# A change to a kernel

A Trainium2 kernel in raw Bass. Each change is traced through the code before it is run; then its result is given, and at the end why.

## The inputs

The reference program's inputs, by name, type and shape:

~~~text
x: float32 [50000, 128]
src: int32 [25000]
dst: int32 [25000]
edge_type_8: int32 [25000]
L0_gnn_W: float32 [128, 128]
L0_gnn_att_src: float32 [1, 4, 32]
L0_gnn_att_dst: float32 [1, 4, 32]
L1_gnn_basis: float32 [3, 4, 128, 128]
L1_gnn_comb: float32 [3, 8, 4]
L1_gnn_w_loop: float32 [3, 128, 128]
L1_gnn_bias: float32 [3, 128]
~~~

## The kernel

This version passes the check below. Parts that the changes do not touch are left out, as marked.

~~~python
import numpy as np
import concourse.bass as bass
from concourse import mybir
from contextlib import ExitStack
N, D, E = 50000, 128, 25000
HEADS, HD = 4, 32
REL, BASES, LAYERS = 8, 4, 3
P = 128
TE = P - 1
G = 3
UG = 2 * G
TURNS = -(-E // (TE * UG))
NT = TURNS * UG
SLOTS = NT * P
J = 4
UNIT = P * J
UNITS = -(-N // UNIT)
LAST_UNIT = N - UNIT
NODE_TURNS = UNITS // 2
BLOCKS = -(-NT // 32)
PLACE_COLS = -(-N // P)
NO_EDGE, NO_SEGMENT = N, N + 1
SKIP = 65536
BIG = 1.0e30
EPS = 1e-5
SLOPE = 0.2
W0 = D + 2 * HEADS
SEG = 2 * D + HEADS
CONSTS = 18
assert UNITS % 2 == 0 and NT * TE >= E
class Order:
    def __init__(self, eng, sem):
        self.eng, self.sem, self.base, self.k = eng, sem, 0, 0
    def mark(self, ins):
        ins.then_inc(self.sem, 1)
        self.k += 1
    def wait(self):
        self.eng.wait_ge(self.sem, self.base + self.k)
def turns(eng, body, n, order=None):
    start = 0
    if order:
        start, order.k, order.base = order.base + order.k, 0, order.base + order.k
    body(0)
    per = order.k if order else 0
    with eng.Fori(1, n - 1) as i:
        if order:
            order.base, order.k = start + i * per, 0
        body(i)
    if order:
        order.base, order.k = start + (n - 1) * per, 0
    body(n - 1)
def wait(eng, sem, value):
    if not (isinstance(value, int) and value <= 0):
        eng.wait_ge(sem, value)
def program(nc, x, src, dst_cols, col_dst, next_dst, dst_gather, etype, scan_dst, tile_ends, consts, W, att,
            basis, comb, w_loop, bias, out):
    fp32, i32 = mybir.dt.float32, mybir.dt.int32
    ALU, ACT, AX = mybir.AluOpType, mybir.ActivationFunctionType, mybir.AxisListType
    with ExitStack() as ctx:
        def sb(name, shape, dt=fp32):
            return ctx.enter_context(nc.sbuf_tensor(name, shape, dt))
        def sem(name):
            return ctx.enter_context(nc.semaphore(name))
        def dram(name, shape, dt=fp32):
            return nc.dram_tensor(name, shape, dt, kind="Internal").ap()
# ... lines 66 to 72 left out
        wl = sb("wl", [P, LAYERS, D])
        basis_sb = sb("basis_sb", [P, LAYERS, BASES * D])
        bias_row = sb("bias_row", [P, LAYERS, D])
# ... lines 76 to 78 left out
        banks = ctx.enter_context(nc.psum_tensor("banks", [P, 8, 512], fp32))
        psum = [banks[:, b, :] for b in range(8)]
        s_const = sem("s_const")
        s_order = sem("s_order")
# ... lines 83 to 130 left out
        place_init = sb("place_init", [P, PLACE_COLS], i32)
        comb_bc = sb("comb_bc", [P, LAYERS, REL, BASES])
        coef = sb("coef", [P, LAYERS, NT, BASES])
        pool_idx = [sb(f"pool_idx{u}", [P, 2 * G], i32) for u in range(2)]
        pool_val = [sb(f"pool_val{u}", [P, G], i32) for u in range(2)]
        headsel = sb("headsel", [P, P])
        tilesel = sb("tilesel", [P, 32])
        logit = sb("logit", [P, BLOCKS * 32 * HEADS])
# ... lines 139 to 149 left out
        ahT = [sb(f"ahT{u}", [P, 2 * G, P]) for u in range(2)]
        e0 = [sb(f"e0{u}", [P, 2, G, W0]) for u in range(2)]
        col_i = [sb(f"col_i{u}", [P, G, P], i32) for u in range(2)]
        same = [sb(f"same{u}", [P, G, P]) for u in range(2)]
        l0 = [sb(f"l0{u}", [P, G, 3 * D]) for u in range(2)]
        msg0 = [sb(f"msg0{u}", [P, G, SEG]) for u in range(2)]
        den, rden, pself = (sb(n_, [P, G, HEADS]) for n_ in ("den", "rden", "pself"))
        t_nbr, t_own = sb("t_nbr", [P, G, D]), sb("t_own", [P, G, D])
        x1e = [sb(f"x1e{u}", [P, G, D]) for u in range(2)]
        hdst = [sb(f"hdst{u}", [P, G, D]) for u in range(2)]
        hnew = [sb(f"hnew{u}", [P, G, D]) for u in range(2)]
        hsrc = [sb(f"hsrc{u}", [P, G, D]) for u in range(2)]
        pairT = [sb(f"pairT{k}", [P, 2 * P]) for k in range(3)]
        msg = [sb(f"msg{k}", [P, D]) for k in range(2)]
        zsum = sb("zsum", [P, G, D])
        s_pool = sem("s_pool")
        s_iota = sem("s_iota")
# ... lines 167 to 179 left out
        b_st = [sem(f"b_st{u}") for u in range(2)]
        b_plain, b_msg, b_carry, b_seg, b_x1, b_var, b_std, b_rs, b_h = (sem("b_" + n_) for n_ in
            ("plain", "msg", "carry", "seg", "x1", "var", "std", "rs", "h"))
        e_ld = [sem(f"e_ld{u}") for u in range(2)]
        e_x1 = [sem(f"e_x1{u}") for u in range(2)]
        e_hs = [sem(f"e_hs{u}") for u in range(2)]
        e_st = [sem(f"e_st{u}") for u in range(2)]
        e_sc = [sem(f"e_sc{u}") for u in range(2)]
        e_t, e_ct, e_y, e_msg, e_carry, e_seg, e_out = (sem("e_" + n_) for n_ in
            ("t", "ct", "y", "msg", "carry", "seg", "out"))
        block = ctx.enter_context(nc.Block())
        def slot_rows(table, g, first=0, lo=0, hi=None):
            t = table[bass.ds(first + g * (G * P), G * P), lo:hi] if hi else table[bass.ds(first + g * (G * P), G * P), :]
            return t.rearrange("(j p) f -> p j f", p=P)
        def heads(ap):
            return ap.rearrange("p g (h d) -> p g h d", h=HEADS)
        def per_head(ap):
            return ap.unsqueeze(3).broadcast_to([P, G, HEADS, HD])
        def unit_rows(table, u):
            first = u * UNIT if not (isinstance(u, int) and u == UNITS - 1) else LAST_UNIT
            return table[bass.ds(first, UNIT), :].rearrange("(p j) f -> p j f", j=J)
        def phase_end(eng, k):
            eng.drain().then_inc(s_phase, 1)
            eng.wait_ge(s_phase, 4 * k)
        def ln_small(dve, order, n, s_std, std_count, s_var, s_rs):
# ... lines 205 to 213 left out
            nc.vector.scalar_tensor_tensor(out=var, in0=sq, scalar=D / 4.0, in1=m2, op0=ALU.mult,
                                           op1=ALU.add).then_inc(s_var, 1)
        def ln_scale(dve, order, n, s_std, std_count, s_rs):
            dve.wait_ge(s_std, std_count)
            order.mark(nc.vector.reciprocal(rstd[:, 0:n], std[:, 0:n]))
            order.wait()
            nc.vector.scalar_tensor_tensor(out=shift[:, 0:n], in0=lnt[:, 0, 0:n], scalar=-0.5, in1=rstd[:, 0:n],
                                           op0=ALU.mult, op1=ALU.mult).then_inc(s_rs, 1)
        def node_stream(eng, body_of, order=None):
            body_of(0, 0, 0, None, None, None)
            def body(i):
                for v in range(2):
                    u = 2 * i + v
                    more = not (isinstance(u, int) and u + 1 >= UNITS)
                    body_of(u + 1 if more else None, 1 - v, i + v, u, v, i)
            turns(eng, body, NODE_TURNS, order)
        @block.sync
        def _(sp):
# ... lines 232 to 247 left out
            def load(u, v, k):
                if not (isinstance(u, int) and u < 2):
                    sp.wait_ge(n_x1, u - 1)
                sp.dma_start(xn[v][:, :, :], unit_rows(x, u)).then_inc(n_x[v], 16)
            def store(u, v, i):
                last = isinstance(u, int) and u == UNITS - 1
                if last:
                    for k in range(4):
                        sp.wait_ge(n_st[k][1 - v], 16 * (i + 1))
                for k, (ready, rows, table) in enumerate(((n_h0, h0n, h_tab[0]), (n_rows[0], h1n, h_tab[1]),
                                                          (n_rows[1], h2n, h_tab[2]), (n_out, on, out))):
                    sp.wait_ge(ready, u + 1)
                    sp.dma_start(unit_rows(table, u), rows[v][:, :, :]).then_inc(n_st[k][v], 16)
            load(0, 0, 0)
            def body(i):
                for v in range(2):
                    u = 2 * i + v
                    if not (isinstance(u, int) and u + 1 >= UNITS):
                        load(u + 1, 1 - v, i)
                    store(u, v, i)
# ... lines 268 to 272 left out
            def a_load(g, u):
                wait(sp, a_same, g - 1)
                sp.dma_start(col_i[u][:, :, :].rearrange("p j c -> p (j c)"),
                             col_dst.rearrange("t c -> (t c)")[bass.ds(g * (G * P), G * P)].partition_broadcast(P))\
                    .then_inc(a_col[u], 16)
            def a_body(i):
                for u in range(2):
# ... lines 280 to 282 left out
                    sp.wait_ge(a_same, g + 1)
                    sp.dma_start(slot_rows(same_tab, g), same[u][:, :, :]).then_inc(a_st[u], 16)
                    sp.wait_ge(a_e0, g + 1)
                    for k in range(2):
# ... lines 287 to 293 left out
            def b_load(g, u):
                wait(sp, b_x1, g - 1)
                sp.dma_start(l0[u][:, :, :], slot_rows(l0_tab, g)).then_inc(b_ld[u], 16)
                sp.dma_start(same[u][:, :, :], slot_rows(same_tab, g)).then_inc(b_ld[u], 16)
            def b_body(i):
                for u in range(2):
                    g = 2 * i + u
                    if not (isinstance(g, int) and g + 1 >= 2 * TURNS):
                        b_load(g + 1, 1 - u)
                    sp.wait_ge(b_x1, g + 1)
                    sp.dma_start(slot_rows(x1_tab, g), x1e[u][:, :, :]).then_inc(b_st[u], 16)
                    sp.wait_ge(b_h, g + 1)
                    sp.dma_start(slot_rows(h_tab[0], g, N), hnew[u][:, :, :]).then_inc(b_st[u], 16)
            b_load(0, 0)
            turns(sp, b_body, TURNS)
            for u in range(2):
                sp.wait_ge(b_st[u], 32 * TURNS)
            phase_end(sp, 3)
            for l in range(LAYERS):
                def e_load(g, u, l=l):
                    wait(sp, e_out, 2 * TURNS * l + g - 1)
                    sp.dma_start(hdst[u][:, :, :], slot_rows(h_tab[l], g, N)).then_inc(e_ld[u], 16)
                    sp.dma_start(same[u][:, :, :], slot_rows(same_tab, g)).then_inc(e_ld[u], 16)
                    if l == LAYERS - 1:
                        sp.dma_start(x1e[u][:, :, :], slot_rows(x1_tab, g)).then_inc(e_x1[u], 16)
                def e_body(i, l=l):
                    for u in range(2):
                        g = 2 * i + u
                        if not (isinstance(g, int) and g + 1 >= 2 * TURNS):
                            e_load(g + 1, 1 - u)
                        if l < LAYERS - 1:
                            sp.wait_ge(e_out, 2 * TURNS * l + g + 1)
                            sp.dma_start(slot_rows(h_tab[l + 1], g, N), hnew[u][:, :, :]).then_inc(e_st[u], 16)
                e_load(0, 0)
                turns(sp, e_body, TURNS)
                if l < LAYERS - 1:
                    for u in range(2):
                        sp.wait_ge(e_st[u], 16 * TURNS * (l + 1))
                phase_end(sp, 4 + l)
        @block.gpsimd
        def _(pool):
            order = Order(pool, p_copy)
            def pool_wait(s, value):
                if isinstance(value, int) and value <= 0:
                    return
                pool.wait_ge(s, value)
                pool.sem_inc(s_pool, 1)
            def copies(u, g, *pairs):
                for to, table in pairs:
                    ins = nc.gpsimd.tensor_copy(to, table[:, bass.ds(g * G, G)])
                    order.mark(ins)
                pool_wait(p_copy, order.base + order.k)
            nc.gpsimd.iota(place_init[:, :], [[1, PLACE_COLS]], base=0, channel_multiplier=PLACE_COLS).then_inc(s_iota, 1)
            nc.gpsimd.iota(slot_row[:, :], [[P, NT]], base=N, channel_multiplier=1).then_inc(s_iota, 1)
            pool.wait_ge(s_iota, 2)
            pool.dma_start(place_tab.rearrange("(p c) o -> p (c o)", p=P), place_init[:, :]).then_inc(s_tab, 16)
            pool.wait_ge(s_tab, 16)
            pool.wait_ge(s_idx, 1)
            def scatter_place(i):
                for u in range(2):
                    pool_wait(p_sc[u], 16 * G * i)
                    copies(u, 2 * i + u, (pool_idx[u][:, 0:G], last_idx), (pool_val[u][:, :], slot_row))
                    for j in range(G):
                        nc.gpsimd.indirect_dma_start(
                            out=place_tab, out_offset=bass.IndirectOffsetOnAxis(ap=pool_idx[u][:, j:j + 1], axis=0),
                            in_=pool_val[u][:, j:j + 1], in_offset=None, bounds_check=N - 1, oob_is_err=False).then_inc(p_sc[u], 16)
            turns(pool, scatter_place, TURNS, order)
            for u in range(2):
                pool.wait_ge(p_sc[u], 16 * G * TURNS)
            def gather_place(i):
                for u in range(2):
                    g = 2 * i + u
                    copies(u, g, (pool_idx[u][:, 0:G], src_i))
                    for j in range(G):
                        nc.gpsimd.indirect_dma_start(
                            out=pool_val[u][:, j:j + 1], out_offset=None, in_=place_tab,
                            in_offset=bass.IndirectOffsetOnAxis(ap=pool_idx[u][:, j:j + 1], axis=0)).then_inc(p_ga[u], 16)
                for u in range(2):
                    pool_wait(p_ga[u], 16 * G * (i + 1))
                    order.mark(nc.gpsimd.tensor_copy(src_row[:, bass.ds((2 * i + u) * G, G)], pool_val[u][:, :]))
            turns(pool, gather_place, TURNS, order)
            def gather_x(i):
                for u in range(2):
                    g = 2 * i + u
                    pool_wait(a_st[u], 64 * i)
                    copies(u, g, (pool_idx[u][:, 0:G], src_i), (pool_idx[u][:, G:2 * G], dstg_i))
                    for k in range(2):
# ... lines 381 to 386 left out
            for l in range(LAYERS):
                pool.wait_ge(s_phase, 4 * (3 + l))
                def gather_h(g, u, l=l):
                    pool_wait(e_t, NT * l + G * (g - 1))
                    copies(u, g, (pool_idx[u][:, 0:G], src_row))
                    for j in range(G):
                        nc.gpsimd.indirect_dma_start(
                            out=hsrc[u][:, j, :], out_offset=None, in_=h_tab[l],
                            in_offset=bass.IndirectOffsetOnAxis(ap=pool_idx[u][:, j:j + 1], axis=0)).then_inc(e_hs[u], 16)
                def layer_turn(i, l=l):
                    for u in range(2):
                        g = 2 * i + u
                        if not (isinstance(g, int) and g + 1 >= 2 * TURNS):
                            gather_h(g + 1, 1 - u)
                        if l == LAYERS - 1:
                            pool_wait(e_sc[u], 16 * G * i)
                            copies(u, g, (pool_val[u][:, :], last_idx))
                            pool_wait(e_out, 2 * TURNS * l + g + 1)
                            for j in range(G):
                                nc.gpsimd.indirect_dma_start(
                                    out=out, out_offset=bass.IndirectOffsetOnAxis(ap=pool_val[u][:, j:j + 1], axis=0),
                                    in_=hnew[u][:, j, :], in_offset=None, bounds_check=N - 1, oob_is_err=False).then_inc(e_sc[u], 16)
                gather_h(0, 0)
                turns(pool, layer_turn, TURNS, order)
            for u in range(2):
                pool.wait_ge(e_sc[u], 16 * G * TURNS)
        @block.scalar
        def _(act):
            act.wait_ge(s_setup, 1)
            def relu_rows(out_rows, in_rows, n):
                for j in range(n):
                    last = nc.scalar.activation(out_rows[:, j, :], in_rows[:, j, :], ACT.Relu,
                                                bias=shift[:, j:j + 1], scale=rstd[:, j:j + 1])
                return last
            def root(s_var, count, s_std, n):
                act.wait_ge(s_var, count)
                nc.scalar.activation(std[:, 0:n], lnt[:, 4, 0:n], ACT.Sqrt, bias=eps[:, :], scale=1.0 / D).then_inc(s_std, 1)
            def first(u, v, i, step):
                if step == 0:
                    root(n_var1, u + 1, n_std1, J)
# ... lines 427 to 429 left out
                elif step == 2:
                    act.wait_ge(n_t, u + 1)
                    nc.scalar.copy(hnT[:, :], psum[1][:, :]).then_inc(n_ht, 1)
                elif step == 3:
                    root(n_var2, u + 1, n_std2, J)
# ... lines 435 to 438 left out
            def relu_bias(u, l, bank):
                act.wait_ge(n_z[l], u + 1)
                nc.scalar.activation(rT[l][:, :], psum[bank][:, :], ACT.Relu, bias=bias_col[:, l:l + 1]).then_inc(n_r[l], 1)
            def rows(u, v, i, l, bank, to):
                act.wait_ge(n_tb[l], u + 1)
                wait(act, n_st[1 + l][v], 16 * i)
                nc.scalar.copy(to[v][:, :, :].rearrange("p j f -> p (j f)"), psum[bank][:, :]).then_inc(n_rows[l], 1)
            def body_of(u1, v1, i1, u2, v2, i2):
                if u1 is not None:
                    first(u1, v1, i1, 0)
                if u2 is not None:
                    act.wait_ge(n_t0, u2 + 1)
                    nc.scalar.copy(hT[0][:, :], psum[0][:, :]).then_inc(n_h0t, 1)
                if u1 is not None:
                    first(u1, v1, i1, 1)
# ... lines 454 to 493 left out
            def plain(g, u, i):
                act.wait_ge(b_ld[u], 32 * (i + 1))
                wait(act, b_seg, G * (g - 1))
                nc.scalar.copy(msg0[u][:, :, D:2 * D], l0[u][:, :, 0:D]).then_inc(b_plain, 1)
                act.wait_ge(b_msg, g + 1)
                act.wait_ge(b_plain, g + 1)
            def carry(g, u, j):
                if j == 0 and isinstance(g, int) and g == 0:
                    held = zeros[:, :]
                else:
                    act.wait_ge(b_seg, G * g + j)
                    held = psum[(G * u + j - 1) % UG][0:1, 0:SEG]
                nc.scalar.copy(msg0[u][0:1, j, :], held).then_inc(b_carry, 1)
            def b_body(i):
                for u in range(2):
# ... lines 509 to 516 left out
                    wait(act, b_st[u], 32 * i)
                    relu_rows(hnew[u], x1e[u], G).then_inc(b_h, 1)
            plain(0, 0, 0)
            carry(0, 0, 0)
            turns(act, b_body, TURNS)
            phase_end(act, 3)
            for l in range(LAYERS):
                def turned(i, j, l=l):
                    i, j = i + j // UG, j % UG
                    if isinstance(i, int) and i >= TURNS:
                        return
                    t = NT * l + UG * i + j
                    act.wait_ge(e_t, t + 1)
                    wait(act, e_seg, t - 2)
                    nc.scalar.copy(pairT[j % 3][:, 1:], psum[j % 2][:, 1:2 * P]).then_inc(e_ct, 1)
                def e_body(i, l=l):
                    for j in range(UG):
                        turned(i, j + 2)
                        t = NT * l + UG * i + j
                        act.wait_ge(e_msg, t + 1)
                        if isinstance(i, int) and i == 0 and j == 0:
                            held = zeros[:, 0:D]
                        else:
                            act.wait_ge(e_seg, t)
                            b = (j - 1) % UG
                            held = psum[4 + b // G][0:1, (b % G) * D:(b % G + 1) * D]
                        nc.scalar.copy(msg[j % 2][0:1, :], held).then_inc(e_carry, 1)
                turned(0, 0)
                turned(0, 1)
                turns(act, e_body, TURNS)
                phase_end(act, 4 + l)
        @block.vector
        def _(dve):
# ... lines 550 to 556 left out
            last.then_inc(s_setup, 1)
            order.mark(nc.vector.tensor_tensor(repeat_f[:, :], dst_i[:, :], next_i[:, :], ALU.is_equal))
            nc.vector.memset(logit[:, :], 0.0)
            for k in range(3):
                nc.vector.memset(pairT[k][:, 0:1], 0.0)
            order.wait()
            nc.vector.scalar_tensor_tensor(out=last_idx[:, :], in0=repeat_f[:, :], scalar=float(SKIP), in1=dst_i[:, :],
                                           op0=ALU.mult, op1=ALU.add).then_inc(s_idx, 1)
            nc.vector.tensor_copy(dst_f[:, :], dst_i[:, :])
            nc.vector.tensor_copy(ends_f[:, :, 0], scan_i[:, :, P - 1])
# ... lines 567 to 584 left out
            def bn(rows, n):
                for j in range(n):
                    last = nc.vector.bn_stats(stats[:, j, :], rows[:, j, :])
                order.mark(last)
            def body_of(u1, v1, i1, u2, v2, i2):
                def add(l):
                    dve.wait_ge(n_r[l], u2 + 1)
                    nc.vector.tensor_tensor(hT[l + 1][:, :], rT[l][:, :], hT[l][:, :], ALU.add).then_inc(n_a[l], 1)
                if u1 is not None:
                    dve.wait_ge(n_x[v1], 16 * (i1 + 1))
# ... lines 595 to 700 left out
            def weigh(g, u, i):
                w = logit[:, bass.ds(g * (G * HEADS), G * HEADS)].rearrange("p (g h) -> p g h", h=HEADS)
                dve.wait_ge(b_ld[u], 32 * (i + 1))
                wait(dve, b_seg, G * (g - 1))
                nc.vector.tensor_tensor(heads(msg0[u][:, :, 0:D]), heads(l0[u][:, :, 0:D]), per_head(w), ALU.mult)
                nc.vector.tensor_copy(msg0[u][:, :, 2 * D:SEG], w).then_inc(b_msg, 1)
            def b_body(i):
                for u in range(2):
# ... lines 709 to 730 left out
                    wait(dve, b_st[u], 32 * i)
                    nc.vector.tensor_tensor(x1e[u][:, :, :], t_own[:, :, :], t_nbr[:, :, :], ALU.add).then_inc(b_x1, 1)
                    dve.wait_ge(b_x1, g + 1)
                    bn(x1e[u], G)
# ... lines 735 to 737 left out
            turns(dve, b_body, TURNS, order)
            phase_end(dve, 3)
            for l in range(LAYERS):
                def message(i, j, l=l):
                    i, j = i + j // UG, j % UG
                    if isinstance(i, int) and i >= TURNS:
                        return
                    t = NT * l + UG * i + j
                    y, m = psum[2 + j % 2], msg[j % 2]
                    dve.wait_ge(e_y, t + 1)
                    wait(dve, e_seg, t - 1)
                    for b in range(BASES):
                        c = coef[:, l, bass.ds(UG * i + j, 1), b]
                        if b == 0:
                            order.mark(nc.vector.tensor_scalar(m[:, :], y[:, 0:D], c, None, ALU.mult))
                        else:
                            order.wait()
                            ins = nc.vector.scalar_tensor_tensor(out=m[:, :], in0=y[:, b * D:(b + 1) * D], scalar=c, in1=m[:, :],
                                                                 op0=ALU.mult, op1=ALU.add)
                            if b < BASES - 1:
                                order.mark(ins)
                            else:
                                ins.then_inc(e_msg, 1)
                def e_body(i, l=l):
                    for j in range(UG):
                        message(i, j + 1)
                        if j % G == G - 1:
                            u = j // G
                            g = 2 * i + u
                            dve.wait_ge(e_seg, NT * l + G * (g + 1))
                            if not (isinstance(g, int) and g + 1 >= 2 * TURNS):
                                dve.wait_ge(e_carry, NT * l + G * (g + 1) + 1)
                            dve.wait_ge(e_ld[u], 32 * (TURNS * l + i + 1))
                            order.mark(nc.vector.tensor_tensor(
                                zsum[:, :, :], psum[4 + u][:, 0:G * D].rearrange("p (g f) -> p g f", g=G),
                                bias_row[:, l:l + 1, :].broadcast_to([P, G, D]), ALU.add))
                            order.wait()
                            if l < LAYERS - 1:
                                wait(dve, e_st[u], 16 * (TURNS * l + i))
                                to = hnew[u][:, :, :]
                            else:
                                to = zsum[:, :, :]
                            ins = nc.vector.scalar_tensor_tensor(
                                out=to.rearrange("p g f -> p (g f)"), in0=zsum[:, :, :].rearrange("p g f -> p (g f)"), scalar=0.0,
                                in1=hdst[u][:, :, :].rearrange("p g f -> p (g f)"), op0=ALU.max, op1=ALU.add)
                            if l == LAYERS - 1:
                                order.mark(ins)
                                order.wait()
                                dve.wait_ge(e_x1[u], 16 * (i + 1))
                                wait(dve, e_sc[u], 16 * G * i)
                                ins = nc.vector.tensor_tensor(hnew[u][:, :, :], zsum[:, :, :], x1e[u][:, :, :], ALU.add)
                            ins.then_inc(e_out, 1)
                message(0, 0)
                turns(dve, e_body, TURNS, order)
                phase_end(dve, 4 + l)
        @block.tensor
        def _(pe):
            pe.wait_ge(s_const, 16 * CONSTS)
            pe.wait_ge(s_setup, 2)
            nc.tensor.transpose(psum[0][:, 0:D], w_rows[:, :], ident[:, :])
            nc.tensor.matmul(psum[0][:, D:W0], w_rows[:, :], att_mat[:, :], start=True, stop=True).then_inc(s_wt, 1)
            pe.wait_ge(s_w0, 1)
            def turn(bank, blocks, n):
                for j in range(n):
                    last = nc.tensor.transpose(psum[bank][:, j * P:(j + 1) * P], blocks(j), ident[:, :])
                return last
            def body_of(u1, v1, i1, u2, v2, i2):
                def through(l, bank):
                    nc.tensor.matmul(psum[bank][:, :], wl[:, l, :], hT[l][:, :], start=True, stop=True).then_inc(n_z[l], 1)
                def back(l, bank):
                    turn(bank, lambda j: hT[l + 1][:, j * P:(j + 1) * P], J).then_inc(n_tb[l], 1)
# ... lines 809 to 873 left out
            phase_end(pe, 3)
            for l in range(LAYERS):
                def to_turn(i, j, l=l):
                    i, j = i + j // UG, j % UG
                    if isinstance(i, int) and i >= TURNS:
                        return
                    t, u = NT * l + UG * i + j, j // G
                    if j % G == 0:
                        pe.wait_ge(e_hs[u], 16 * G * (TURNS * l + i + 1))
                        pe.wait_ge(e_ld[u], 32 * (TURNS * l + i + 1))
                    wait(pe, e_ct, t - 1)
                    nc.tensor.transpose(psum[j % 2][:, 0:P], hdst[u][:, j % G, :], ident[:, :])
                    nc.tensor.transpose(psum[j % 2][:, P:2 * P], hsrc[u][:, j % G, :], ident[:, :]).then_inc(e_t, 1)
                def project(i, j, l=l):
                    i, j = i + j // UG, j % UG
                    if isinstance(i, int) and i >= TURNS:
                        return
                    t = NT * l + UG * i + j
                    pe.wait_ge(e_ct, t + 1)
                    wait(pe, e_msg, t - 1)
                    nc.tensor.matmul(psum[2 + j % 2][:, :], pairT[j % 3][:, P:2 * P], basis_sb[:, l, :], start=True, stop=True)\
                        .then_inc(e_y, 1)
                def e_body(i, l=l):
                    for j in range(UG):
                        to_turn(i, j + 2)
                        project(i, j + 1)
                        t, u = NT * l + UG * i + j, j // G
                        if j % G == 0:
                            wait(pe, e_out, 2 * TURNS * l + 2 * i + u - 1)
                        pe.wait_ge(e_carry, t + 1)
                        at = psum[4 + u][:, (j % G) * D:(j % G + 1) * D]
                        nc.tensor.matmul(at, same[u][:, j % G, :], msg[j % 2][:, :], start=True, stop=False)
                        nc.tensor.matmul(at, pairT[j % 3][:, 0:P], wl[:, l, :], start=False, stop=True).then_inc(e_seg, 1)
                to_turn(0, 0)
                to_turn(0, 1)
                project(0, 0)
                turns(pe, e_body, TURNS)
                phase_end(pe, 4 + l)
def kernel(**inputs):
    import concourse.bacc as bacc
    from concourse.bass_utils import run_bass_kernel_spmd as run
    a = {k: np.asarray(v) for k, v in inputs.items()}
    src, dst, etype = a["src"], a["dst"], a["edge_type_8"]
    def slots(edge_values, first_column, pad):
        rest = np.full(NT * TE - E, pad, np.int32)
        body = np.concatenate([edge_values.astype(np.int32), rest]).reshape(NT, TE)
        return np.concatenate([first_column.reshape(NT, 1).astype(np.int32), body], axis=1)
    zero = np.zeros(NT, np.int32)
    padded = np.concatenate([dst, np.full(NT * TE - E, NO_EDGE, np.int32)]).reshape(NT, TE)
    ends = padded[:, -1]
    before = np.concatenate([np.full(1, NO_SEGMENT, np.int32), ends[:-1]])
    follow = np.concatenate([dst[1:], np.full(1, NO_SEGMENT, np.int32)])
    dst_slots = slots(dst, before, NO_EDGE)
    all_tiles = np.concatenate([dst_slots, np.full((BLOCKS * 32 - NT, P), NO_EDGE, np.int32)])
    scan = np.repeat(all_tiles.reshape(BLOCKS, 32, 1, P), HEADS, axis=2).transpose(1, 2, 0, 3).reshape(P, BLOCKS * P)
    tile_ends = np.stack([all_tiles[:, P - 1], all_tiles[:, 1]])
    tl, hd = np.arange(P) // HEADS, np.arange(P) % HEADS
    consts = np.concatenate([
        np.eye(P), np.arange(P)[:, None] // HD == np.arange(HEADS)[None, :],
        hd[:, None] == hd[None, :], tl[:, None] == np.arange(32)[None, :]], axis=1).astype(np.float32)
    arrays = {
        "x": a["x"], "src": slots(src, zero, 0).T, "dst_cols": dst_slots.T, "col_dst": slots(dst, ends, NO_EDGE),
        "next_dst": slots(follow, before, NO_EDGE).T, "dst_gather": slots(dst, zero, 0).T,
        "etype": slots(etype, zero, 0).T, "scan_dst": scan, "tile_ends": tile_ends, "consts": consts,
        "W": a["L0_gnn_W"], "att": np.stack([a["L0_gnn_att_src"].reshape(D), a["L0_gnn_att_dst"].reshape(D)], axis=1),
        "basis": a["L1_gnn_basis"], "comb": a["L1_gnn_comb"], "w_loop": a["L1_gnn_w_loop"], "bias": a["L1_gnn_bias"],
    }
    arrays = {f"in_{k}": np.ascontiguousarray(v) for k, v in arrays.items()}
    nc = bacc.Bacc("TRN2", target_bir_lowering=False, num_devices=1)
    aps = [nc.dram_tensor(k, v.shape, mybir.dt.from_np(v.dtype), kind="ExternalInput").ap() for k, v in arrays.items()]
    aps.append(nc.dram_tensor("out", (N, D), mybir.dt.float32, kind="ExternalOutput").ap())
    program(nc, *aps)
    return run(nc, [arrays], core_ids=[0]).results[0]["out"]
~~~

## The check

Each version is built for the chip and then run in the instruction-level simulator with its race detector on. The run must end, and the outputs must be finite and agree with the reference within bounds. A version can fail by a data race, a semaphore race, a deadlock, NaN or inf, wrong values, a read of memory that it has not written, or a refusal by the build. The simulator fills memory that was never written with NaN and refuses most reads of bytes that still belong to an earlier tile. The race detector takes semaphore waits and drains, with what follows from them, as order. Queue order serves between TensorE's matmuls and transposes, except in the row-tile case below; on another engine it does not order a compute instruction's write after an earlier compute instruction's read, whatever the distance. It also counts as data races, when nothing orders them, two engines on one PSUM bank and 32-partition quadrant, reads included; two matmuls from different row tiles of one tiling mode into one bank and quadrant; and two Pool instructions in which different Q7 cores both read or both write the same 16 partitions, the cores being counted from each operand's start partition. A wait on an engine's compute instruction covers its earlier compute instructions. Most reads of SBUF or PSUM bytes last written under another tensor's name are refused, padding included.

## Change 1, to the kernel above

~~~diff
--- before.py
+++ after.py
@@ -9,8 +9,11 @@
 TE = P - 1
 G = 3
 UG = 2 * G
-TURNS = -(-E // (TE * UG))
-NT = TURNS * UG
+LG = 4 * G
+L_TURNS = -(-E // (TE * LG))
+NT = L_TURNS * LG
+TURNS = NT // UG
+SLOTS_G = 4
 SLOTS = NT * P
 J = 4
 UNIT = P * J
@@ -27,6 +30,7 @@
 W0 = D + 2 * HEADS
 SEG = 2 * D + HEADS
 CONSTS = 18
+GROUPS = NT // G
 assert UNITS % 2 == 0 and NT * TE >= E
 class Order:
     def __init__(self, eng, sem):
@@ -131,8 +135,8 @@
         place_init = sb("place_init", [P, PLACE_COLS], i32)
         comb_bc = sb("comb_bc", [P, LAYERS, REL, BASES])
         coef = sb("coef", [P, LAYERS, NT, BASES])
-        pool_idx = [sb(f"pool_idx{u}", [P, 2 * G], i32) for u in range(2)]
-        pool_val = [sb(f"pool_val{u}", [P, G], i32) for u in range(2)]
+        pool_idx = [sb(f"pool_idx{u}", [P, 2 * G], i32) for u in range(SLOTS_G)]
+        pool_val = [sb(f"pool_val{u}", [P, G], i32) for u in range(SLOTS_G)]
         headsel = sb("headsel", [P, P])
         tilesel = sb("tilesel", [P, 32])
         logit = sb("logit", [P, BLOCKS * 32 * HEADS])
@@ -150,17 +154,17 @@
         ahT = [sb(f"ahT{u}", [P, 2 * G, P]) for u in range(2)]
         e0 = [sb(f"e0{u}", [P, 2, G, W0]) for u in range(2)]
         col_i = [sb(f"col_i{u}", [P, G, P], i32) for u in range(2)]
-        same = [sb(f"same{u}", [P, G, P]) for u in range(2)]
+        same = [sb(f"same{u}", [P, G, P]) for u in range(SLOTS_G)]
         l0 = [sb(f"l0{u}", [P, G, 3 * D]) for u in range(2)]
         msg0 = [sb(f"msg0{u}", [P, G, SEG]) for u in range(2)]
         den, rden, pself = (sb(n_, [P, G, HEADS]) for n_ in ("den", "rden", "pself"))
         t_nbr, t_own = sb("t_nbr", [P, G, D]), sb("t_own", [P, G, D])
-        x1e = [sb(f"x1e{u}", [P, G, D]) for u in range(2)]
-        hdst = [sb(f"hdst{u}", [P, G, D]) for u in range(2)]
-        hnew = [sb(f"hnew{u}", [P, G, D]) for u in range(2)]
-        hsrc = [sb(f"hsrc{u}", [P, G, D]) for u in range(2)]
-        pairT = [sb(f"pairT{k}", [P, 2 * P]) for k in range(3)]
-        msg = [sb(f"msg{k}", [P, D]) for k in range(2)]
+        x1e = [sb(f"x1e{u}", [P, G, D]) for u in range(SLOTS_G)]
+        hdst = [sb(f"hdst{u}", [P, G, D]) for u in range(SLOTS_G)]
+        hnew = [sb(f"hnew{u}", [P, G, D]) for u in range(SLOTS_G)]
+        hsrc = [sb(f"hsrc{u}", [P, G, D]) for u in range(SLOTS_G)]
+        pairT = [sb(f"pairT{k}", [P, 2 * P]) for k in range(UG)]
+        msg = [sb(f"msg{k}", [P, D]) for k in range(UG)]
         zsum = sb("zsum", [P, G, D])
         s_pool = sem("s_pool")
         s_iota = sem("s_iota")
@@ -180,13 +184,15 @@
         b_st = [sem(f"b_st{u}") for u in range(2)]
         b_plain, b_msg, b_carry, b_seg, b_x1, b_var, b_std, b_rs, b_h = (sem("b_" + n_) for n_ in
             ("plain", "msg", "carry", "seg", "x1", "var", "std", "rs", "h"))
-        e_ld = [sem(f"e_ld{u}") for u in range(2)]
-        e_x1 = [sem(f"e_x1{u}") for u in range(2)]
-        e_hs = [sem(f"e_hs{u}") for u in range(2)]
-        e_st = [sem(f"e_st{u}") for u in range(2)]
-        e_sc = [sem(f"e_sc{u}") for u in range(2)]
-        e_t, e_ct, e_y, e_msg, e_carry, e_seg, e_out = (sem("e_" + n_) for n_ in
-            ("t", "ct", "y", "msg", "carry", "seg", "out"))
+        e_ld = [sem(f"e_ld{u}") for u in range(SLOTS_G)]
+        e_x1 = [sem(f"e_x1{u}") for u in range(SLOTS_G)]
+        e_hs = [sem(f"e_hs{u}") for u in range(SLOTS_G)]
+        e_st = [sem(f"e_st{u}") for u in range(SLOTS_G)]
+        e_sc = [sem(f"e_sc{u}") for u in range(SLOTS_G)]
+        e_z, e_relu = sem("e_z"), sem("e_relu")
+        e_msg1, e_msg2 = sem("e_msg1"), sem("e_msg2")
+        e_t, e_ct, e_y, e_first, e_msg, e_carry, e_seg, e_out = (sem("e_" + n_) for n_ in
+            ("t", "ct", "y", "first", "msg", "carry", "seg", "out"))
         block = ctx.enter_context(nc.Block())
         def slot_rows(table, g, first=0, lo=0, hi=None):
             t = table[bass.ds(first + g * (G * P), G * P), lo:hi] if hi else table[bass.ds(first + g * (G * P), G * P), :]
@@ -311,24 +317,25 @@
             phase_end(sp, 3)
             for l in range(LAYERS):
                 def e_load(g, u, l=l):
-                    wait(sp, e_out, 2 * TURNS * l + g - 1)
+                    wait(sp, e_out, GROUPS * l + g + 1 - SLOTS_G)
                     sp.dma_start(hdst[u][:, :, :], slot_rows(h_tab[l], g, N)).then_inc(e_ld[u], 16)
                     sp.dma_start(same[u][:, :, :], slot_rows(same_tab, g)).then_inc(e_ld[u], 16)
                     if l == LAYERS - 1:
                         sp.dma_start(x1e[u][:, :, :], slot_rows(x1_tab, g)).then_inc(e_x1[u], 16)
                 def e_body(i, l=l):
-                    for u in range(2):
-                        g = 2 * i + u
-                        if not (isinstance(g, int) and g + 1 >= 2 * TURNS):
-                            e_load(g + 1, 1 - u)
+                    for u in range(SLOTS_G):
+                        g = SLOTS_G * i + u
+                        if not (isinstance(g, int) and g + SLOTS_G - 1 >= GROUPS):
+                            e_load(g + SLOTS_G - 1, (u - 1) % SLOTS_G)
                         if l < LAYERS - 1:
-                            sp.wait_ge(e_out, 2 * TURNS * l + g + 1)
+                            sp.wait_ge(e_out, GROUPS * l + g + 1)
                             sp.dma_start(slot_rows(h_tab[l + 1], g, N), hnew[u][:, :, :]).then_inc(e_st[u], 16)
-                e_load(0, 0)
-                turns(sp, e_body, TURNS)
+                for u in range(SLOTS_G - 1):
+                    e_load(u, u)
+                turns(sp, e_body, L_TURNS)
                 if l < LAYERS - 1:
-                    for u in range(2):
-                        sp.wait_ge(e_st[u], 16 * TURNS * (l + 1))
+                    for u in range(SLOTS_G):
+                        sp.wait_ge(e_st[u], 16 * L_TURNS * (l + 1))
                 phase_end(sp, 4 + l)
         @block.gpsimd
         def _(pool):
@@ -387,29 +394,30 @@
             for l in range(LAYERS):
                 pool.wait_ge(s_phase, 4 * (3 + l))
                 def gather_h(g, u, l=l):
-                    pool_wait(e_t, NT * l + G * (g - 1))
+                    pool_wait(e_t, NT * l + G * (g + 1 - SLOTS_G))
                     copies(u, g, (pool_idx[u][:, 0:G], src_row))
                     for j in range(G):
                         nc.gpsimd.indirect_dma_start(
                             out=hsrc[u][:, j, :], out_offset=None, in_=h_tab[l],
                             in_offset=bass.IndirectOffsetOnAxis(ap=pool_idx[u][:, j:j + 1], axis=0)).then_inc(e_hs[u], 16)
                 def layer_turn(i, l=l):
-                    for u in range(2):
-                        g = 2 * i + u
-                        if not (isinstance(g, int) and g + 1 >= 2 * TURNS):
-                            gather_h(g + 1, 1 - u)
+                    for u in range(SLOTS_G):
+                        g = SLOTS_G * i + u
+                        if not (isinstance(g, int) and g + SLOTS_G - 1 >= GROUPS):
+                            gather_h(g + SLOTS_G - 1, (u - 1) % SLOTS_G)
                         if l == LAYERS - 1:
                             pool_wait(e_sc[u], 16 * G * i)
                             copies(u, g, (pool_val[u][:, :], last_idx))
-                            pool_wait(e_out, 2 * TURNS * l + g + 1)
+                            pool_wait(e_out, GROUPS * l + g + 1)
                             for j in range(G):
                                 nc.gpsimd.indirect_dma_start(
                                     out=out, out_offset=bass.IndirectOffsetOnAxis(ap=pool_val[u][:, j:j + 1], axis=0),
                                     in_=hnew[u][:, j, :], in_offset=None, bounds_check=N - 1, oob_is_err=False).then_inc(e_sc[u], 16)
-                gather_h(0, 0)
-                turns(pool, layer_turn, TURNS, order)
-            for u in range(2):
-                pool.wait_ge(e_sc[u], 16 * G * TURNS)
+                for u in range(SLOTS_G - 1):
+                    gather_h(u, u)
+                turns(pool, layer_turn, L_TURNS, order)
+            for u in range(SLOTS_G):
+                pool.wait_ge(e_sc[u], 16 * G * L_TURNS)
         @block.scalar
         def _(act):
             act.wait_ge(s_setup, 1)
@@ -522,28 +530,40 @@
             phase_end(act, 3)
             for l in range(LAYERS):
                 def turned(i, j, l=l):
-                    i, j = i + j // UG, j % UG
-                    if isinstance(i, int) and i >= TURNS:
+                    i, j = i + j // LG, j % LG
+                    if isinstance(i, int) and i >= L_TURNS:
                         return
-                    t = NT * l + UG * i + j
+                    t = NT * l + LG * i + j
                     act.wait_ge(e_t, t + 1)
-                    wait(act, e_seg, t - 2)
-                    nc.scalar.copy(pairT[j % 3][:, 1:], psum[j % 2][:, 1:2 * P]).then_inc(e_ct, 1)
+                    wait(act, e_seg, t - UG + 1)
+                    nc.scalar.copy(pairT[j % UG][:, 1:], psum[j % 2][:, 1:2 * P]).then_inc(e_ct, 1)
+                def first_term(i, j, l=l):
+                    i, j = i + j // LG, j % LG
+                    if isinstance(i, int) and i >= L_TURNS:
+                        return
+                    t = NT * l + LG * i + j
+                    act.wait_ge(e_y, t + 1)
+                    wait(act, e_seg, t - UG + 1)
+                    nc.scalar.activation(msg[j % UG][:, :], psum[2 + j % 3][:, 0:D], ACT.Copy,
+                                         scale=coef[:, l, bass.ds(LG * i + j, 1), 0]).then_inc(e_first, 1)
                 def e_body(i, l=l):
-                    for j in range(UG):
-                        turned(i, j + 2)
-                        t = NT * l + UG * i + j
+                    for j in range(LG):
+                        turned(i, j + 3)
+                        t = NT * l + LG * i + j
                         act.wait_ge(e_msg, t + 1)
                         if isinstance(i, int) and i == 0 and j == 0:
                             held = zeros[:, 0:D]
                         else:
                             act.wait_ge(e_seg, t)
                             b = (j - 1) % UG
-                            held = psum[4 + b // G][0:1, (b % G) * D:(b % G + 1) * D]
-                        nc.scalar.copy(msg[j % 2][0:1, :], held).then_inc(e_carry, 1)
-                turned(0, 0)
-                turned(0, 1)
-                turns(act, e_body, TURNS)
+                            held = psum[5 + b // G][0:1, (b % G) * D:(b % G + 1) * D]
+                        nc.scalar.copy(msg[j % UG][0:1, :], held).then_inc(e_carry, 1)
+                        first_term(i, j + 2)
+                for j in range(3):
+                    turned(0, j)
+                for j in range(2):
+                    first_term(0, j)
+                turns(act, e_body, L_TURNS)
                 phase_end(act, 4 + l)
         @block.vector
         def _(dve):
@@ -557,7 +577,7 @@
             last.then_inc(s_setup, 1)
             order.mark(nc.vector.tensor_tensor(repeat_f[:, :], dst_i[:, :], next_i[:, :], ALU.is_equal))
             nc.vector.memset(logit[:, :], 0.0)
-            for k in range(3):
+            for k in range(UG):
                 nc.vector.memset(pairT[k][:, 0:1], 0.0)
             order.wait()
             nc.vector.scalar_tensor_tensor(out=last_idx[:, :], in0=repeat_f[:, :], scalar=float(SKIP), in1=dst_i[:, :],
@@ -738,57 +758,63 @@
             turns(dve, b_body, TURNS, order)
             phase_end(dve, 3)
             for l in range(LAYERS):
-                def message(i, j, l=l):
-                    i, j = i + j // UG, j % UG
-                    if isinstance(i, int) and i >= TURNS:
+                def term(i, j, b, l=l):
+                    i, j = i + j // LG, j % LG
+                    if isinstance(i, int) and i >= L_TURNS:
                         return
-                    t = NT * l + UG * i + j
-                    y, m = psum[2 + j % 2], msg[j % 2]
-                    dve.wait_ge(e_y, t + 1)
-                    wait(dve, e_seg, t - 1)
-                    for b in range(BASES):
-                        c = coef[:, l, bass.ds(UG * i + j, 1), b]
-                        if b == 0:
-                            order.mark(nc.vector.tensor_scalar(m[:, :], y[:, 0:D], c, None, ALU.mult))
-                        else:
-                            order.wait()
-                            ins = nc.vector.scalar_tensor_tensor(out=m[:, :], in0=y[:, b * D:(b + 1) * D], scalar=c, in1=m[:, :],
-                                                                 op0=ALU.mult, op1=ALU.add)
-                            if b < BASES - 1:
-                                order.mark(ins)
-                            else:
-                                ins.then_inc(e_msg, 1)
+                    t = NT * l + LG * i + j
+                    if b == 1:
+                        dve.wait_ge(e_first, t + 1)
+                    else:
+                        dve.wait_ge(e_msg1 if b == 2 else e_msg2, t + 1)
+                    nc.vector.scalar_tensor_tensor(
+                        out=msg[j % UG][:, :], in0=psum[2 + j % 3][:, b * D:(b + 1) * D], scalar=coef[:, l, bass.ds(LG * i + j, 1), b],
+                        in1=msg[j % UG][:, :], op0=ALU.mult, op1=ALU.add).then_inc((e_msg1, e_msg2, e_msg)[b - 1], 1)
+                def sum_bias(g, u, l=l):
+                    dve.wait_ge(e_seg, NT * l + G * (g + 1))
+                    wait(dve, e_out, GROUPS * l + g)
+                    nc.vector.tensor_tensor(
+                        zsum[:, :, :], psum[5 + u % 2][:, 0:G * D].rearrange("p (g f) -> p g f", g=G),
+                        bias_row[:, l:l + 1, :].broadcast_to([P, G, D]), ALU.add).then_inc(e_z, 1)
+                def relu_add(g, u, i, l=l):
+                    dve.wait_ge(e_ld[u], 32 * (L_TURNS * l + i + 1))
+                    if l < LAYERS - 1:
+                        wait(dve, e_st[u], 16 * (L_TURNS * l + i))
+                        to = hnew[u][:, :, :]
+                    else:
+                        to = zsum[:, :, :]
+                    dve.wait_ge(e_z, GROUPS * l + g + 1)
+                    ins = nc.vector.scalar_tensor_tensor(
+                        out=to.rearrange("p g f -> p (g f)"), in0=zsum[:, :, :].rearrange("p g f -> p (g f)"), scalar=0.0,
+                        in1=hdst[u][:, :, :].rearrange("p g f -> p (g f)"), op0=ALU.max, op1=ALU.add)
+                    ins.then_inc(e_relu if l == LAYERS - 1 else e_out, 1)
+                def add_x1(g, u, i, l=l):
+                    if l == LAYERS - 1:
+                        dve.wait_ge(e_x1[u], 16 * (i + 1))
+                        wait(dve, e_sc[u], 16 * G * i)
+                        dve.wait_ge(e_relu, g + 1)
+                        nc.vector.tensor_tensor(hnew[u][:, :, :], zsum[:, :, :], x1e[u][:, :, :], ALU.add).then_inc(e_out, 1)
                 def e_body(i, l=l):
-                    for j in range(UG):
-                        message(i, j + 1)
-                        if j % G == G - 1:
-                            u = j // G
-                            g = 2 * i + u
-                            dve.wait_ge(e_seg, NT * l + G * (g + 1))
-                            if not (isinstance(g, int) and g + 1 >= 2 * TURNS):
-                                dve.wait_ge(e_carry, NT * l + G * (g + 1) + 1)
-                            dve.wait_ge(e_ld[u], 32 * (TURNS * l + i + 1))
-                            order.mark(nc.vector.tensor_tensor(
-                                zsum[:, :, :], psum[4 + u][:, 0:G * D].rearrange("p (g f) -> p g f", g=G),
-                                bias_row[:, l:l + 1, :].broadcast_to([P, G, D]), ALU.add))
-                            order.wait()
-                            if l < LAYERS - 1:
-                                wait(dve, e_st[u], 16 * (TURNS * l + i))
-                                to = hnew[u][:, :, :]
-                            else:
-                                to = zsum[:, :, :]
-                            ins = nc.vector.scalar_tensor_tensor(
-                                out=to.rearrange("p g f -> p (g f)"), in0=zsum[:, :, :].rearrange("p g f -> p (g f)"), scalar=0.0,
-                                in1=hdst[u][:, :, :].rearrange("p g f -> p (g f)"), op0=ALU.max, op1=ALU.add)
-                            if l == LAYERS - 1:
-                                order.mark(ins)
-                                order.wait()
-                                dve.wait_ge(e_x1[u], 16 * (i + 1))
-                                wait(dve, e_sc[u], 16 * G * i)
-                                ins = nc.vector.tensor_tensor(hnew[u][:, :, :], zsum[:, :, :], x1e[u][:, :, :], ALU.add)
-                            ins.then_inc(e_out, 1)
-                message(0, 0)
-                turns(dve, e_body, TURNS, order)
+                    for j in range(LG):
+                        u = j // G
+                        g = SLOTS_G * i + u
+                        put = j % G == 1 and not (isinstance(g, int) and g == 0)
+                        term(i, j + 1, 1)
+                        term(i, j, 3)
+                        if put:
+                            dve.wait_ge(e_carry, NT * l + G * g + 1)
+                            sum_bias(g - 1, (u - 1) % SLOTS_G)
+                        term(i, j + 1, 2)
+                        if put:
+                            relu_add(g - 1, (u - 1) % SLOTS_G, i if u else i - 1)
+                        if j % G == 2 and not (isinstance(g, int) and g == 0):
+                            add_x1(g - 1, (u - 1) % SLOTS_G, i if u else i - 1)
+                term(0, 0, 1)
+                term(0, 0, 2)
+                turns(dve, e_body, L_TURNS)
+                sum_bias(GROUPS - 1, SLOTS_G - 1)
+                relu_add(GROUPS - 1, SLOTS_G - 1, L_TURNS - 1)
+                add_x1(GROUPS - 1, SLOTS_G - 1, L_TURNS - 1)
                 phase_end(dve, 4 + l)
         @block.tensor
         def _(pe):
@@ -874,40 +900,41 @@
             phase_end(pe, 3)
             for l in range(LAYERS):
                 def to_turn(i, j, l=l):
-                    i, j = i + j // UG, j % UG
-                    if isinstance(i, int) and i >= TURNS:
+                    i, j = i + j // LG, j % LG
+                    if isinstance(i, int) and i >= L_TURNS:
                         return
-                    t, u = NT * l + UG * i + j, j // G
+                    t, u = NT * l + LG * i + j, j // G
                     if j % G == 0:
-                        pe.wait_ge(e_hs[u], 16 * G * (TURNS * l + i + 1))
-                        pe.wait_ge(e_ld[u], 32 * (TURNS * l + i + 1))
+                        pe.wait_ge(e_hs[u], 16 * G * (L_TURNS * l + i + 1))
+                        pe.wait_ge(e_ld[u], 32 * (L_TURNS * l + i + 1))
                     wait(pe, e_ct, t - 1)
                     nc.tensor.transpose(psum[j % 2][:, 0:P], hdst[u][:, j % G, :], ident[:, :])
                     nc.tensor.transpose(psum[j % 2][:, P:2 * P], hsrc[u][:, j % G, :], ident[:, :]).then_inc(e_t, 1)
                 def project(i, j, l=l):
-                    i, j = i + j // UG, j % UG
-                    if isinstance(i, int) and i >= TURNS:
+                    i, j = i + j // LG, j % LG
+                    if isinstance(i, int) and i >= L_TURNS:
                         return
-                    t = NT * l + UG * i + j
+                    t = NT * l + LG * i + j
                     pe.wait_ge(e_ct, t + 1)
-                    wait(pe, e_msg, t - 1)
-                    nc.tensor.matmul(psum[2 + j % 2][:, :], pairT[j % 3][:, P:2 * P], basis_sb[:, l, :], start=True, stop=True)\
+                    wait(pe, e_msg, t - 2)
+                    nc.tensor.matmul(psum[2 + j % 3][:, :], pairT[j % UG][:, P:2 * P], basis_sb[:, l, :], start=True, stop=True)\
                         .then_inc(e_y, 1)
                 def e_body(i, l=l):
-                    for j in range(UG):
-                        to_turn(i, j + 2)
-                        project(i, j + 1)
-                        t, u = NT * l + UG * i + j, j // G
+                    for j in range(LG):
+                        to_turn(i, j + 3)
+                        project(i, j + 2)
+                        t, u = NT * l + LG * i + j, j // G
                         if j % G == 0:
-                            wait(pe, e_out, 2 * TURNS * l + 2 * i + u - 1)
+                            wait(pe, e_out, GROUPS * l + SLOTS_G * i + u - 1)
+                        at = psum[5 + u % 2][:, (j % G) * D:(j % G + 1) * D]
                         pe.wait_ge(e_carry, t + 1)
-                        at = psum[4 + u][:, (j % G) * D:(j % G + 1) * D]
-                        nc.tensor.matmul(at, same[u][:, j % G, :], msg[j % 2][:, :], start=True, stop=False)
-                        nc.tensor.matmul(at, pairT[j % 3][:, 0:P], wl[:, l, :], start=False, stop=True).then_inc(e_seg, 1)
-                to_turn(0, 0)
-                to_turn(0, 1)
-                project(0, 0)
-                turns(pe, e_body, TURNS)
+                        nc.tensor.matmul(at, pairT[j % UG][:, 0:P], wl[:, l, :], start=True, stop=False)
+                        nc.tensor.matmul(at, same[u][:, j % G, :], msg[j % UG][:, :], start=False, stop=True).then_inc(e_seg, 1)
+                for j in range(3):
+                    to_turn(0, j)
+                for j in range(2):
+                    project(0, j)
+                turns(pe, e_body, L_TURNS)
                 phase_end(pe, 4 + l)
 def kernel(**inputs):
     import concourse.bacc as bacc
~~~

### Trace

**Step 1. The diff in order.**
- Constants: `LG` = 12, `L_TURNS` = ceil(25000/1524) = 17, `NT` = 204 (was 198), `TURNS` = 34 (was 33), `SLOTS_G` = 4, `GROUPS` = 68.
- Tensors: `pool_idx`, `pool_val`, `same`, `x1e`, `hdst`, `hnew`, `hsrc` go to 4 copies; `pairT`, `msg` to 6.
- Semaphores: `e_ld`, `e_x1`, `e_hs`, `e_st`, `e_sc` go to 4; `e_z`, `e_relu`, `e_msg1`, `e_msg2`, `e_first` are new.
- Sync and Pool: loads and gathers run three groups ahead.
- Scalar: `turned` leads by 3 and `first_term` is new; segment banks are 5 and 6.
- Vector: `message` splits into `term` 1 to 3; the output splits into `sum_bias`, `relu_add`, `add_x1`, one group late. The `pairT` memset covers 6.
- Tensor: y banks are 2, 3, 4; the two matmuls of a segment swap.

**Step 2. Sizes and earlier phases.** 34 * 6 = 17 * 12 = 204 and 2 * 34 = 4 * 17 = 68. `BLOCKS` stays 7, so 224 scan rows cover 204 tiles. Slots hold 25908 edges, 908 of them padding. Edge 25000 falls in tile 196, so tiles 197 to 203 are whole padding; the old layout already had tile 197 like that. Padding has `next_dst` equal to `dst`, except possibly at an end, and any index is N or N + SKIP, above `bounds_check=N - 1`. Column 0 compares `before` with `before`, so it is skipped too. Parts of a_body and b_body are left out; their printed counts all scale with `TURNS`.

**Step 3. Bank and slot arithmetic across the turn.** 12 is divisible by 2, 3 and 6, so j%2, j%3 and j%UG continue across turns. Group g uses bank 5 + u%2. For j = 7 the carry has b = 6%6 = 0, bank 5 column block 0; tile 6 has u = 2, bank 5, block 0. For j = 0 in turn 1, b = 5: bank 6, block 2; tile 11 has u = 3, bank 6, block 2. They agree. Bank 7 is unused here.

**Step 4. Is an input slot refilled too early?** Sync loads group g only after `e_out >= GROUPS*l + g + 1 - 4`, so group g - 4 is out. That output follows its `e_seg`, hence its transposes and `same` matmuls, and the Vector reads of `hdst` and `x1e`. At g = 4 the value is 1. Turn 0 loads groups 3 to 6, after the prologue's 0 to 2. The last turn loads 67 at g = 64 and stops. Pool gathers g after `e_t >= NT*l + 3(g-3)`, the transposes of g - 4; those waited for all 48 `e_hs` increments, so the index reads are over too. The new slots 2 and 3 are written by these transfers under their own names before use.

**Step 5. Can a DMA count be met by other increments?** `e_ld[u]` reaches 32(17l+i+1); the next loads of u need the group's `e_out`, which follows that wait. `e_hs[u]` gains 48 per use and is fenced by `e_t`. `e_st[u]` and `e_sc[u]` gain theirs only after the next `e_out`, behind the Vector wait. `e_x1` is waited before `e_out`. The final values 16*17*(l+1) and 48*17 match. Pool's `order` has four gather copies per ordinary turn plus four output copies in the last layer; `turns` measures either from body 0.

**Step 6. The y banks.** Tensor writes y(t) after `wait(pe, e_msg, t - 2)`, so message t - 3 is finished in that bank. Its chain e_first, e_msg1, e_msg2, e_msg puts the Scalar read and all three Vector reads before it. Scalar reads y(t) after `e_y`; Vector starts only after `e_first`. Is there a Scalar and Vector collision on the bank? The chain excludes it. Transpose bank t%2 is reused after `e_ct >= t-1`, copy t - 2 complete.

**Step 7. `msg` and `pairT`.** Both are rewritten for t after `e_seg >= t-5`, matmul t - 6 complete. The Trainium skill says that a Vector read after write can be stale even on one engine, and that a semaphore removes this. Term 2 has `e_msg1`, term 3 has `e_msg2`; the carry waits for `e_msg`, then Tensor waits for `e_carry`. Column 0 of `pairT[3..5]` is written by the widened memset, phases earlier.

**Step 8. Segment banks.** Carry t reads t - 1 after `e_seg >= t`. Could the moved matmul start write that bank during it? `pe.wait_ge(e_carry, t + 1)` still stands before both matmuls. `sum_bias(g-1)` comes after `e_carry >= NT*l + G*g + 1` and then waits for `e_seg`, so Scalar's last read of the bank is finished. Tensor returns to the bank for g + 1 after `e_out` covers g - 1. The final `sum_bias` has no following carry; `e_seg` 204 already covers the carries. With `start=True` on the first of each adjacent pair, the bank's bits are cleared, but earlier blocks are complete and keep their data.

**Step 9. `zsum`.** `sum_bias(g)` waits for `e_out >= 68l+g`, after the last read of group g - 1. `relu_add` waits for `e_z`; `add_x1` waits for `e_relu >= g+1`, which is incremented only in the last layer. At turn 1, j = 1, the arguments are g = 3, u = 3, i - 1 = 0: the `e_st` target is 0 in layer 0 and passes, and `e_ld[3]` is 32. At turn 16 the first deferred group is 63 with i - 1 = 15; the tail handles 67 with 16.

**Step 10. Cycle of waits.** Prologue: to_turn(2) needs only copy 0; projects 0 and 1 need copies 0 and 1; Scalar then does terms 0 and 1. Vector body 0 runs term(1,1), then term(0,3), giving `e_msg` 1; carry 0 follows. In a middle body t, Vector needs e_first(t+1), issued in Scalar body t - 1, from project(t+1) in Tensor body t - 1. Tensor's project(t+2) needs message t - 1 and copy t + 2, both from body t - 1. At t = 3(g+1) Tensor needs group g - 1 out, done at the latest in Vector body 3g+2 (the last layer), which needs y(3g+3) from Tensor body 3g+1. No cycle. In the last turn, helpers past 17 return alike on all three engines; term(16,11,3) still runs.

**Step 11. Operands and space.** `first_term` is Copy with a PSUM input, SBUF output and a [P, 1] scale; the Trainium skill allows pointer scale on that engine. `coef` is read after the phase 3 barrier, and Vector enters the layers with no later write to it. Vector ops take one PSUM tensor each. Growth is about 20.8 KB per partition; printed tensors now total near 101 KB, but the omitted ones prevent a full total. Semaphores grow by 15.

**Step 12. Weighing.** No fault is found. The riskiest new access is the Vector read of bank 5 or 6 in `sum_bias` beside Scalar's carry read; `dve.wait_ge(e_carry, NT*l + G*g + 1)` closes it. Remaining doubt lies in space and in the builder's handling of the pointer scale. The forecast is a pass.

Verdict before the run: it passes the check (chance of passing: 83 in 100).

### Result

The version passed the check.

## Why change 1 passed

A near version failed with a data race:

~~~text
RaceCondition: Single-core race (core 0)
READ(zsum) without proper synchronization with prior op WRITE(zsum) which is DVE instruction #5584, but this READ is only synchronized with DVE instructions through #5582.
Prior Instruction I-5396 : DVE TensorTensor wait:S[e_seg]>=R[DVE_tmp_5390] out=[dt.float32@zsum_set:[[384, 128], [1, 384]]] in=[dt.float32@banks_set+3072:[[4096, 128], [1, 384]], dt.float32@bias_row_set:[[384, 128], [0, 3], [1, 128]]] op=AluOpType.add  update:S[s_order]++1
[cut]
~~~

From that version to this one (the hunks that bear on the fault; 2 others are left out):

~~~diff
--- before.py
+++ after.py
@@ -190,4 +190,5 @@
         e_st = [sem(f"e_st{u}") for u in range(SLOTS_G)]
         e_sc = [sem(f"e_sc{u}") for u in range(SLOTS_G)]
+        e_z, e_relu = sem("e_z"), sem("e_relu")
         e_msg1, e_msg2 = sem("e_msg1"), sem("e_msg2")
         e_t, e_ct, e_y, e_first, e_msg, e_carry, e_seg, e_out = (sem("e_" + n_) for n_ in
@@ -772,7 +773,8 @@
                 def sum_bias(g, u, l=l):
                     dve.wait_ge(e_seg, NT * l + G * (g + 1))
-                    order.mark(nc.vector.tensor_tensor(
+                    wait(dve, e_out, GROUPS * l + g)
+                    nc.vector.tensor_tensor(
                         zsum[:, :, :], psum[5 + u % 2][:, 0:G * D].rearrange("p (g f) -> p g f", g=G),
-                        bias_row[:, l:l + 1, :].broadcast_to([P, G, D]), ALU.add))
+                        bias_row[:, l:l + 1, :].broadcast_to([P, G, D]), ALU.add).then_inc(e_z, 1)
                 def relu_add(g, u, i, l=l):
                     dve.wait_ge(e_ld[u], 32 * (L_TURNS * l + i + 1))
@@ -782,17 +784,14 @@
                     else:
                         to = zsum[:, :, :]
-                    order.wait()
+                    dve.wait_ge(e_z, GROUPS * l + g + 1)
                     ins = nc.vector.scalar_tensor_tensor(
                         out=to.rearrange("p g f -> p (g f)"), in0=zsum[:, :, :].rearrange("p g f -> p (g f)"), scalar=0.0,
                         in1=hdst[u][:, :, :].rearrange("p g f -> p (g f)"), op0=ALU.max, op1=ALU.add)
-                    if l == LAYERS - 1:
-                        order.mark(ins)
-                    else:
-                        ins.then_inc(e_out, 1)
+                    ins.then_inc(e_relu if l == LAYERS - 1 else e_out, 1)
                 def add_x1(g, u, i, l=l):
                     if l == LAYERS - 1:
                         dve.wait_ge(e_x1[u], 16 * (i + 1))
                         wait(dve, e_sc[u], 16 * G * i)
-                        order.wait()
+                        dve.wait_ge(e_relu, g + 1)
                         nc.vector.tensor_tensor(hnew[u][:, :, :], zsum[:, :, :], x1e[u][:, :, :], ALU.add).then_inc(e_out, 1)
                 def e_body(i, l=l):
@@ -813,5 +812,5 @@
                 term(0, 0, 1)
                 term(0, 0, 2)
-                turns(dve, e_body, L_TURNS, order)
+                turns(dve, e_body, L_TURNS)
                 sum_bias(GROUPS - 1, SLOTS_G - 1)
                 relu_add(GROUPS - 1, SLOTS_G - 1, L_TURNS - 1)
~~~

The place most likely to break was the moved output code on Vector. `put` needs `g` above 0, so body 0 runs three `sum_bias` calls and every ordinary turn runs four. The near version counted them with `order.mark`, and `turns(dve, e_body, L_TURNS, order)` takes `per` from body 0. From the code, per = 3 in layers 0 and 1. Turn 2 then starts from base 6 past the start, though 7 marks were made, so `order.wait()` in `relu_add` asks for one too few.

The message shows this: the `zsum` write carries `s_order` +1, yet the read is ordered only through #5582 while the write is #5584. Likely #5582 is `term(i, j + 1, 1)`, which `e_msg1` covers. Offset 3072 is bank 6, which fits group 7, the first output in turn 2; the message names no layer or turn.

The passing version waits with `dve.wait_ge(e_z, GROUPS * l + g + 1)`, a count taken from the group number, so unequal bodies do not matter. `wait(dve, e_out, GROUPS * l + g)` and `e_relu` cover the overwrite and the last layer's read. The deciding rule is from the code (`turns`) and from the check, whose race detector takes semaphore waits and drains as order; that a same-engine read after write on Vector can be stale, and that a semaphore removes this, is in the Trainium skill's Vector page.

On a chip. No chip run of this version is shown, and a pass in the simulator leaves that open.

The trace in hindsight. The forecast was right. Step 9 decided it: it closes `zsum` by `e_z`, `e_out` and `e_relu`, with absolute counts, and its turn 1 and turn 16 values recount correctly. It did not remark that body 0 makes three deferred outputs against four later, the point where the near version failed; step 5 applied the body 0 measure to Pool alone, where bodies 0 and 1 make equal marks. Step 2 on the earlier phases and step 11 on `coef` and space rest partly on left-out lines. The pass settles step 12's doubts about space and the pointer scale for the build and simulator.

To carry over. When work is deferred by one group in a loop whose semaphore counts are scaled from its first body, count the marks in the first and an ordinary body; if they differ, check that the waits use counts taken from the group index.
